# A change to a kernel

A Trainium2 kernel in raw Bass. Each change is traced through the code before it is run; then its result is given, and at the end why.

## The inputs

From the reference program:

~~~python
kernel_name = 'mk_pixart_resid_d1_seqx_r8_b65e8d'
~~~

The reference program's inputs, by name, type and shape:

~~~text
x: float32 [4, 512, 128]
ctx_1024: float32 [4, 77, 128]
condB_tau: float32 [4]
fside_BxS2_0: float32 [4, 77]
L0_xcond_Wq: float32 [128, 128]
L0_xcond_bq: float32 [128]
L0_xcond_Wk: float32 [128, 128]
L0_xcond_bk: float32 [128]
L0_xcond_Wv: float32 [128, 128]
L0_xcond_bv: float32 [128]
L0_xcond_Wo: float32 [128, 128]
L0_xcond_bo: float32 [128]
L0_ffn_expert_sel: float32 [64, 128]
L0_ffn_keys: float32 [64, 128, 128]
L0_ffn_values: float32 [64, 128, 128]
~~~

## The kernel

This version passes the check below. Parts that the changes do not touch are left out, as marked.

~~~python
from contextlib import ExitStack
import concourse.bass as bass
from concourse import mybir
F32 = mybir.dt.float32
BF16 = mybir.dt.bfloat16
F32R = mybir.dt.float32r
I32 = mybir.dt.int32
U32 = mybir.dt.uint32
ALU = mybir.AluOpType
ACT = mybir.ActivationFunctionType
AX = mybir.AxisListType
P = 128
B, L, D = 4, 512, 128
S = 77
H, E = 16, 8
HG = 4
NG = H // HG
R = HG * S
TR = R - 2 * P
RP = 2 * P + P // 2
UP = 5
NU = NG // 2 * UP
HR = HG * E
T = L // P
NT = B * T
NE, TOPK = 64, 4
GROUP = (2, 2)
# ... lines 28 to 47 left out
def block_kernel(nc, x, ctx_in, tau, fside, Wq, bq, Wk, bk, Wv, bv, Wo, bo, esel, keys, values, out, xs, ys):
    xf = x.rearrange("b l d -> (b l) d")
    of = out.rearrange("b l d -> (b l) d")
    with ExitStack() as stack:
        def sb(name, shape, dt=F32):
            return stack.enter_context(nc.sbuf_tensor(name, shape, dt))
        def sem(name):
            return stack.enter_context(nc.semaphore(name))
        x_sb = sb("x_sb", [P, NT, D])
        x1_sb = x_sb
        xn2_sb = sb("xn2_sb", [P, NT, D])
        keys_sb = sb("keys_sb", [P, NE, P])
        vals_sb = sb("vals_sb", [P, NE, D])
        wT = sb("wT", [P, 4, D])
        selT = sb("selT", [P, NE])
        bq_col = sb("bq_col", [P, 1])
        bkS = sb("bkS", [3 * HR, NG])
        bv_bc = sb("bv_bc", [P, D])
        bo_bc = sb("bo_bc", [P, D])
        tau_bc = sb("tau_bc", [P, B])
        K3 = sb("K3", [P, NG, B, S], F32R)
        vt = sb("vt", [P, B, 3, D])
        Vx = [sb(f"Vb{k}", [P, NU * OC + PC - VC]) for k in range(2)]
        Vb = [z[:, 0:NU * OC].rearrange("p (v c) -> p v c", c=OC) for z in Vx]
        ident = sb("ident", [P, P])
# ... lines 73 to 84 left out
        pflt = sb("pflt", [P, 5])
        hrow = sb("hrow", [P, HG])
        hmask = sb("hmask", [P, HG])
        isd0 = sb("isd0", [P, 1])
        isd = sb("isd", [P, 1])
        rm = sb("rm", [P, 3])
# ... lines 91 to 94 left out
        mhalf = sb("mhalf", [P, T])
# ... lines 96 to 98 left out
        ve1 = sb("ve1", [P, T])
        rs1 = sb("rs1", [P, T])
        nm1 = sb("nm1", [P, T])
        nmean1 = sb("nmean1", [P, T])
# ... lines 103 to 106 left out
        qs = [sb(f"qs{k}", [P, NG, L], F32R) for k in range(2)]
        Ks = [sb(f"Ks{k}", [P, NG, R], F32R) for k in range(2)]
# ... lines 109 to 111 left out
        PT = [sb(f"PT{k}", [P, NU, L]) for k in range(2)]
# ... lines 113 to 117 left out
        ve2 = sb("ve2", [P, T])
        rs2 = sb("rs2", [P, T])
        nm2 = sb("nm2", [P, T])
        nmean2 = sb("nmean2", [P, T])
# ... lines 122 to 154 left out
        pt0 = PT[0][:].rearrange("p v l -> p (v l)")
        pt1 = PT[1][:].rearrange("p v l -> p (v l)")
        o = 0
        w_nat = pt1[:, o:o + 4 * D].rearrange("p (j d) -> p j d", d=D)
        o += 4 * D
        ctx_nat = pt1[0:S, o:o + B * D].rearrange("p (b d) -> p b d", b=B)
        o += B * D
        sel_nat = pt1[0:NE, o:o + D]
# ... lines 163 to 172 stand in the diff
        prods = [[z.rearrange("p (t k e) -> p t k e", k=TOPK, e=NE) for z in (late if n == B - 1 else early)]
                 for n in range(B)]
        free = [pt0[:, t * TOPK * D:(t + 1) * TOPK * D] for t in range(8)]
        for z in qs:
# ... lines 177 to 183 left out
        xT, ve, hT = room[4:6], room[9:11], (room[8], room[11])
# ... lines 185 to 187 left out
        psA = stack.enter_context(nc.psum_tensor("psA", [P, NG, 512], F32))
        psB = [stack.enter_context(nc.psum_tensor(f"psB{k}", [P, 512], F32)) for k in range(2)]
# ... lines 190 to 203 stand in the diff
        ones_set = sem("ones_set")
        zero_set = sem("zero_set")
        ctxT_zeroed = sem("ctxT_zeroed")
# ... lines 207 to 216 stand in the diff
        hmask_set = sem("hmask_set")
        rm_set = sem("rm_set")
        iota_set = sem("iota_set")
        wT_ps = sem("wT_ps")
# ... lines 221 to 232 stand in the diff
        kT_ps = sem("kT_ps")
        kTf_set = sem("kTf_set")
        k3h_set = sem("k3h_set")
        k3_set = sem("k3_set")
        delta_set = sem("delta_set")
        v_ps = sem("v_ps")
        vt_sb = sem("vt_sb")
        vb_set = sem("vb_set")
        den_set = sem("den_set")
# ... lines 242 to 244 left out
        ln1_rstd = sem("ln1_rstd")
        xn1_ready = sem("xn1_ready")
# ... lines 247 to 252 left out
        rden_done = sem("rden_done")
        isd0_set = sem("isd0_set")
# ... lines 255 to 262 stand in the diff
        ve_done = sem("ve_done")
        ve2_done = sem("ve2_done")
# ... lines 265 to 279 left out
        ln2_rstd = sem("ln2_rstd")
        xn2_done = sem("xn2_done")
# ... lines 282 to 293 left out
        nm1_done = sem("nm1_done")
        nm2_done = sem("nm2_done")
# ... lines 296 to 339 left out
        def store_rows(sp, m, k):
            sp.wait_ge(g_y_sb, at(m, 1))
            sp.dma_start(ys[bass.ds(at(m) * (CH * P), CH * P), :].rearrange("(p a) d -> p a d", p=P),
                         yb[k].rearrange("p (a d) -> p a d", a=CH)).then_inc(y_out[k], 16)
        @block.sync
# ... lines 345 to 359 stand in the diff
            for j in range(half):
                sp.dma_start(xs[j * zr:(j + 1) * zr, :].rearrange("(p r) d -> p (r d)", p=P), zero[:]).then_inc(zeroed[0], 16)
            sp.dma_start(keys_sb[:], keys.rearrange("e d k -> d e k")).then_inc(k_in, 16)
            sp.dma_start(vals_sb[:], values.rearrange("e k v -> k e v")).then_inc(v_in, 16)
            for j in range(half, TILE0[-1] * RW // zr):
                sp.dma_start(xs[j * zr:(j + 1) * zr, :].rearrange("(p r) d -> p (r d)", p=P), zero[:]).then_inc(zeroed[1], 16)
            def next_rows(m, after):
                sp.wait_ge(g_xT_ps, at(m, 2))
                load_rows(sp, (m[0], m[1] + UN + 1), after)
            second = TILE0[1] // CT
            sp.wait_ge(scattered[0], 16 * TG[0] * TOPK)
            sp.wait_ge(etab_done, 1)
# ... lines 372 to 393 left out
            with sp.Fori(0, NT // 2) as r:
                t0 = r * 2
                for k in range(2):
                    sp.wait_ge(acc_done, t0 * TOPK + (k + 1) * TOPK)
                    sp.dma_start(of[bass.ds((t0 + k) * P, P), :], ot[k]).then_inc(o_out[k], 16)
            for k in range(2):
                sp.wait_ge(o_out[k], 16 * NT // 2)
# ... lines 401 to 406 stand in the diff
            g.iota(pidx[:], pattern=[[0, 1]], base=0, channel_multiplier=1).then_inc(iota_set, 1)
            g.iota(iota_e[:], pattern=[[1, NE]], base=0, channel_multiplier=0,
# ... lines 409 to 413 left out
            g.memset(mhalf[:], -0.5).then_inc(small_set, 1)
            pool.wait_ge(ones_set, 3)
            g.affine_select(out=ident[:], in_=onesf[:], pattern=[[-1, P]], compare_op=ALU.is_equal, fill=0.0,
# ... lines 417 to 423 stand in the diff
            eye = ident[:].rearrange("p (g c) -> p g () c", g=NG)
            g.tensor_copy(selq[:, :, 0:2, :], eye.broadcast_to([P, NG, 2, HR])).then_inc(selq_set, 1)
# ... lines 426 to 471 stand in the diff
            scatters = []
            def scatter(count):
                for _ in range(min(count, len(scatters))):
                    j = scatters.pop(0)
                    g.indirect_dma_start(out=xs[:, :], out_offset=bass.IndirectOffsetOnAxis(ap=slots[:, j:j + 1], axis=0),
                                         in_=xn2_sb[:, j // TOPK, :], in_offset=None).then_inc(scattered[j // (TG[0] * TOPK)], 16)
            def take_slots(n):
                pool.wait_ge(slots_done, n + 1)
                pool.wait_ge(xn2_done, n + 1)
                pool.wait_ge(zeroed[POOL[n]], 16 * CAP[POOL[n]] * RW // (P * ZW))
                scatters.extend(n * T * TOPK + j for j in range(T * TOPK))
            def spread_values(b):
                pool.wait_ge(vt_sb, b + 1)
# ... lines 485 to 487 left out
                for p in range(NG // 2):
                    for a in range(2):
                        cols = slice((p + 2 * a) * HR, (p + 2 * a + 1) * HR)
                        v0, tail = UP * p + 2 * a, UP * p + UP - 1
                        g.tensor_tensor(vb[:, v0:v0 + 2, a * VC:a * VC + HR].rearrange("p c (h e) -> p c h e", h=HG),
                                        vt[:, b, 0:2, cols].rearrange("p c (h e) -> p c h e", h=HG),
                                        vmask[:, 0:2, :].rearrange("p c h -> p c h ()").broadcast_to([P, 2, HG, E]),
                                        ALU.mult)
                        ins = g.tensor_tensor(vb[:, tail:tail + 1, a * VC:a * VC + HR].rearrange("p c (h e) -> p c h e", h=HG),
                                              vt[:, b, 2:3, cols].rearrange("p c (h e) -> p c h e", h=HG),
# ... lines 498 to 518 stand in the diff
            pool.wait_ge(vb_zeroed, 2)
            for vb in Vb:
                for p in range(NG // 2):
                    for a in range(2):
                        v0, tail = UP * p + 2 * a, UP * p + UP - 1
# ... lines 524 to 537 stand in the diff
            rstd2(0)
            spread_values(2)
            spread_keys(3, 1)
# ... lines 541 to 564 left out
        @block.scalar
# ... lines 566 to 577 stand in the diff
                    ins = a.activation(dst[:, t, :], src[:, n * T + t, :], ACT.Identity, bias=nm[:, t:t + 1], scale=rs[:, t:t + 1])
                ins.then_inc(done, 1)
            def norm1(n):
                if n:
                    act.wait_ge(xnT_ps, n)
# ... lines 583 to 593 stand in the diff
                    act.wait_ge(q_ps, n)
                a.copy(xnT[:], psA[:, NG - 1, :]).then_inc(xnT_sb, 1)
            def copy_q(n):
# ... lines 597 to 599 left out
                a.activation(qh[:], psA[:, 2, :], ACT.Identity, bias=bq_col[:, 0:1]).then_inc(qh_sb, 1)
            def copy_stack(n, k, g0, g1):
                act.wait_ge(isd0_set, 2)
                for gi in range(g0, g1):
                    act.wait_ge(stack_ps, NG * n + gi + 1)
                    a.activation(qs[k][:, gi, :], psA[:, gi, :], ACT.Identity, bias=isd0[:, 0:1]).then_inc(stack_sb, 1)
# ... lines 606 to 609 left out
            def exps(n, k, v0, v1):
                for v in range(v0, v1):
                    act.wait_ge(b_ps, NU * n + v + 1)
                    a.activation(PT[0][:, v, :], psB[v % 2][:], ACT.Exp, scale=SCALE).then_inc(exp_done, 1)
            def copy_aT(n):
# ... lines 615 to 617 left out
                a.copy(aT[:], psO[:]).then_inc(aT_sb, 1)
            def copy_xn2T(n):
                act.wait_ge(xn2T_ps, n + 1)
                a.copy(xn2Ts[n], turned[n][:, 0:L]).then_inc(xn2T_sb, 1)
            def exp_logits(n):
                act.wait_ge(lg_ps, n + 1)
                if n:
# ... lines 625 to 635 stand in the diff
            for n in range(B):
                k = n % 2
                more = n + 1 < B
# ... lines 639 to 644 stand in the diff
                if n:
# ... lines 646 to 720 left out
        def _(dve):
# ... lines 722 to 729 left out
            v.tensor_copy(pflt[:, 0:4], pint[:, 0:4]).then_inc(pflt_set, 1)
            dve.wait_ge(pflt_set, 1)
            v.tensor_scalar(isd[:], pflt[:, 3:4], float(HG), None, ALU.is_equal).then_inc(isd_set, 1)
            v.memset(isd0[0:3 * HR], 0.0).then_inc(isd0_set, 1)
            v.tensor_scalar(isd0[3 * HR:P], pflt[3 * HR:P, 3:4], float(HG), None, ALU.is_equal).then_inc(isd0_set, 1)
# ... lines 735 to 744 stand in the diff
                ins.then_inc(stats, 1)
            def ln_aggr(n, st, mv, nmean, ve, stats, aggr, eps):
# ... lines 747 to 752 left out
                v.tensor_scalar(ve[:], mv[:, :, 1:2].rearrange("p t a -> p (t a)"), EPS, None, ALU.add).then_inc(eps, 1)
            def x_tile(n, t):
                return x_sb[:, bass.ds(n * T + t, 1), :].rearrange("p a d -> p (a d)")
# ... lines 756 to 762 stand in the diff
                ln_aggr(n, st1, mv1, nmean1, ve1, ln1_stats, ln1_aggr, ve_done)
            def low_q(n):
                dve.wait_ge(qh_sb, n + 1)
                if n:
                    dve.wait_ge(stack_ps, NG * n)
                v.scalar_tensor_tensor(out=ql[:], in0=psA[:, 2, :], scalar=bq_col[:, 0:1], in1=qh[:].bitcast(F32),
                                       op0=ALU.add, op1=ALU.subtract).then_inc(ql_sb, 1)
            def maxima(n, k, u0, u1):
                for u in range(u0, u1):
                    t, p = u // 2, u % 2
                    dve.wait_ge(a_ps, 2 * T * n + u + 1)
                    v.tensor_reduce(mx[k][:, t, 8 * p:8 * p + 8].rearrange("p (a h) -> p a h", a=2),
                                    psA[:, 2 * p:2 * p + 2, 0:R].rearrange("p a (h s) -> p a h s", h=HG),
                                    AX.X, ALU.max).then_inc(max_done, 1)
# ... lines 777 to 942 left out
            norm1_stats(0)
            dve.wait_ge(wkT_ps, 1)
            v.tensor_copy(wkS, psB[1][:, 0:D].rearrange("p (g c) -> p g () c", g=NG).broadcast_to([P, NG, 3, HR])
# ... lines 946 to 1003 stand in the diff
            residual(0)
            norm2_stats(0)
            maxima(2, 0, 0, 4)
# ... lines 1007 to 1107 left out
            for t in range(NT):
# ... lines 1109 to 1111 left out
                for c in range(TOPK):
# ... lines 1113 to 1116 left out
                    v.scalar_tensor_tensor(out=ot[t % 2], in0=gb[t][:, c, :], scalar=gates[:, j:j + 1],
                                           in1=prev, op0=ALU.mult, op1=ALU.add).then_inc(acc_done, 1)
# ... lines 1119 to 1145 stand in the diff
                for t in range(T):
                    ins = t_.transpose(dst[:, t * P:(t + 1) * P], src[:, t, :], ident[:])
                ins.then_inc(done, 1)
            def turn_xn1(n):
                pe.wait_ge(xn1_ready, n + 1)
                if n:
                    pe.wait_ge(max_done, 2 * T * n)
                transposes(xn1, psA[:, NG - 1, :], xnT_ps)
            def project_q(n):
                pe.wait_ge(xnT_sb, n + 1)
                t_.matmul(psA[:, 2, :], wT[:, 0, :], xnT[:], start=True, stop=True).then_inc(q_ps, 1)
            def stack_q(n, k):
# ... lines 1158 to 1160 left out
                for gi in range(NG):
                    t_.matmul(psA[:, gi, :], selq[:, gi, 0:4].rearrange("p r c -> p (r c)"), qh[:], start=True, stop=False)
                    t_.matmul(psA[:, gi, :], selq[:, gi, 2:6].rearrange("p r c -> p (r c)"), ql[:], start=False, stop=True
# ... lines 1164 to 1172 stand in the diff
                for gi in range(2 * p, 2 * p + 2):
                    ins = t_.matmul(psA[:, gi, 0:R], qs[k][:, gi, t * P:(t + 1) * P], Ks[k][:, gi, 0:R],
                                    start=True, stop=True)
# ... lines 1176 to 1181 stand in the diff
                    ins = t_.transpose(mTp[:, t * P:(t + 1) * P],
                                       negm[:, t * NG:(t + 1) * NG, :].rearrange("p g j -> p (g j)"), identb[:])
                ins.then_inc(mT_ps, 1)
            def scores(n, k, v0, v1):
                for v in range(v0, v1):
                    p, j = v // UP, v % UP
# ... lines 1188 to 1193 stand in the diff
                        t_.matmul(psB[v % 2][:], Ks[k][:, g, c * P:(c + 1) * P], qs[k][:, g, :], start=True, stop=True
                                  ).then_inc(b_ps, 1)
# ... lines 1196 to 1199 left out
            def attend(n, v):
                p, j = v // UP, v % UP
                if v == 0:
# ... lines 1203 to 1208 stand in the diff
                vx = Vx[n % 2][:, v * OC:(v + 1) * OC]
                cols = bass.AP(vx.tensor, vx.offset, [list(vx.ap[0]), [VC, 2], [1, PC]])
# ... lines 1211 to 1245 left out
            def count(n):
# ... lines 1247 to 1257 left out
            def turn_table(i):
                pe.wait_ge(ej_done, i + 1)
                if i:
# ... lines 1261 to 1294 stand in the diff
                shift_rows(n)
                if more:
                    turn_xn1(n + 1)
                if n >= 2:
                    count(n - 2)
                if more:
                    project_q(n + 1)
# ... lines 1302 to 1308 stand in the diff
                if n:
                    project_out(n - 1)
                scores(n, k, 2, 3)
                attend(n, 0)
                turn = 4 if n == 2 else 2
# ... lines 1314 to 1319 stand in the diff
                        turn_xn2(n - 1)
                    if 0 < n < B - 1 and u == turn + 1:
# ... lines 1322 to 1385 left out
            def step(m, arrived):
                base, off = m
# ... lines 1388 to 1425 left out
~~~

## The check

Each version is built for the chip and then run in the instruction-level simulator with its race detector on. The run must end, and the outputs must be finite and agree with the reference within bounds. A version can fail by a data race, a semaphore race, a deadlock, NaN or inf, wrong values, a read of memory that it has not written, or a refusal by the build. The simulator fills memory that was never written with NaN and refuses most reads of bytes that still belong to an earlier tile.

## Change 1, to the kernel above

~~~diff
--- before.py
+++ after.py
@@ -163,10 +163,10 @@
         o += D
         KTf = pt1[:, o:o + NG * B * S].rearrange("p (g r) -> p g r", g=NG)
         o += NG * B * S
-        tau_rep, delta_bc, dl, d3 = [pt1[:, o + j * B * S:o + (j + 1) * B * S] for j in range(4)]
+        delta_bc, dl, d3 = [pt1[:, o + j * B * S:o + (j + 1) * B * S] for j in range(1, 4)]
         wkS = pt1[:, o + 5 * B * S:o + 5 * B * S + NG * 3 * HR].rearrange("p (g r c) -> p g r c", g=NG, r=3)
         dh = pt1[:, o + 4 * B * S:o + 5 * B * S].bitcast(F32R)
-        ctxT = pt0[:, 0:B * RP].rearrange("p (b r) -> p b r", b=B)
+        ctxT = xn2_sb[:].rearrange("p t d -> p (t d)")[:, 0:B * RP].rearrange("p (b r) -> p b r", b=B)
         xn2Ts = [aT[:]] * 2 + [pt1[:, (NU - 3) * L:(NU - 2) * L]] * 2
         early = [pt1[:, j * CH * P:(j + 1) * CH * P] for j in (NU - 2, NU - 1)]
         late = [xn1[:].rearrange("p t d -> p (t d)"), xnT[:]]
@@ -190,14 +190,15 @@
         psO = stack.enter_context(nc.psum_tensor("psO", [P, 512], F32))
         psM = stack.enter_context(nc.psum_tensor("psM", [P, 512], F32))
         mTp = psM[:, 0:256].bitcast(BF16)
+        first_keys = [psA[:, g, 0:S] for g in range(NG - 1)] + [psO[:, 0:S]]
         ops = psO[:].rearrange("p (a c) -> p a c", c=PC)
         cnts = [psA[:, 0], psA[:, 0], psA[:, 0], psA[:, 3]]
         tabs = [psA[0:1, 1], psA[0:1, 2]]
         turned = [psM] * 2 + [psA[:, 3]] * 2
         lgs = [psM] * 2 + [psA[:, 2]] * 2
-        x0_in, x_in, k_in, v_in = sem("x0_in"), sem("x_in"), sem("k_in"), sem("v_in")
-        w_in = sem("w_in")
-        b_in = sem("b_in")
+        x0_in, x1_in, x_in, k_in, v_in = sem("x0_in"), sem("x1_in"), sem("x_in"), sem("k_in"), sem("v_in")
+        kc_in, wq_in, wvo_in = sem("kc_in"), sem("wq_in"), sem("wvo_in")
+        b_in, delta_in = sem("b_in"), sem("delta_in")
         late_in = sem("late_in")
         zeroed = [sem(f"zeroed{g}") for g in range(len(GROUP))]
         scattered = [sem(f"scattered{g}") for g in range(len(GROUP))]
@@ -207,10 +208,8 @@
         kb_zeroed = sem("kb_zeroed")
         negm_zeroed = sem("negm_zeroed")
         ident_set = sem("ident_set")
-        identb_set = sem("identb_set")
-        tri_set = sem("tri_set")
         small_set = sem("small_set")
-        vm0_set = sem("vm0_set")
+        vm_set = sem("vm_set")
         vmask_set = sem("vmask_set")
         pint_set = sem("pint_set")
         pflt_set = sem("pflt_set")
@@ -221,12 +220,12 @@
         wT_sb = sem("wT_sb")
         ctxT_ps = sem("ctxT_ps")
         ctxT_sb = sem("ctxT_sb")
+        ctxR_sb = sem("ctxR_sb")
         selT_ps = sem("selT_ps")
         selT_sb = sem("selT_sb")
         wkT_ps = sem("wkT_ps")
         wkS_set = sem("wkS_set")
         isd_set = sem("isd_set")
-        tau_set = sem("tau_set")
         dh_set = sem("dh_set")
         dl_set = sem("dl_set")
         d3_set = sem("d3_set")
@@ -255,8 +254,6 @@
         selq_zeroed = sem("selq_zeroed")
         selq_set = sem("selq_set")
         vb_zeroed = sem("vb_zeroed")
-        vm1_set = sem("vm1_set")
-        vm2_set = sem("vm2_set")
         ql_sb = sem("ql_sb")
         kb_ready = sem("kb_ready")
         mT_sb = sem("mT_sb")
@@ -345,15 +342,17 @@
         def _(sp):
             xv = xf.rearrange("(t p) d -> p t d", p=P)
             sp.dma_start(x_sb[:, 0:T], xv[:, 0:T]).then_inc(x0_in, 16)
-            sp.dma_start(w_nat[:, 1], Wk).then_inc(w_in, 16)
-            sp.dma_start(ctx_nat, ctx_in.rearrange("b s d -> s b d")).then_inc(w_in, 16)
-            for j, w in ((0, Wq), (2, Wv), (3, Wo)):
-                sp.dma_start(w_nat[:, j], w).then_inc(w_in, 16)
-            sp.dma_start(x_sb[:, T:NT], xv[:, T:NT]).then_inc(x_in, 16)
+            sp.dma_start(w_nat[:, 1], Wk).then_inc(kc_in, 16)
+            sp.dma_start(ctx_nat, ctx_in.rearrange("b s d -> s b d")).then_inc(kc_in, 16)
+            sp.dma_start(w_nat[:, 0], Wq).then_inc(wq_in, 16)
+            for j, w in ((2, Wv), (3, Wo)):
+                sp.dma_start(w_nat[:, j], w).then_inc(wvo_in, 16)
+            sp.dma_start(x_sb[:, T:2 * T], xv[:, T:2 * T]).then_inc(x1_in, 16)
             sp.dma_start(sel_nat, esel).then_inc(late_in, 16)
             with nc.allow_non_contiguous_dma(reason="broadcast rows, small"):
                 sp.dma_start(bv_bc[:], bv.rearrange("(a d) -> a d", a=1).broadcast_to([P, D])).then_inc(late_in, 16)
                 sp.dma_start(bo_bc[:], bo.rearrange("(a d) -> a d", a=1).broadcast_to([P, D])).then_inc(late_in, 16)
+            sp.dma_start(x_sb[:, 2 * T:NT], xv[:, 2 * T:NT]).then_inc(x_in, 16)
             sp.wait_ge(zero_set, 1)
             zr = P * ZW
             half = CAP[0] * RW // zr
@@ -401,6 +400,22 @@
         @block.gpsimd
         def _(pool):
             g = nc.gpsimd
+            def rstd(n, nmean, ve, rs, nm, eps, done, nm_done):
+                pool.wait_ge(eps, n + 1)
+                g.tensor_tensor(rs[:], ve[:], mhalf[:], ALU.pow).then_inc(done, 1)
+                pool.wait_ge(done, n + 1)
+                g.tensor_tensor(nm[:], nmean[:], rs[:], ALU.mult).then_inc(nm_done, 1)
+            def rstd1(n):
+                if n:
+                    pool.wait_ge(xn1_ready, n)
+                rstd(n, nmean1, ve1, rs1, nm1, ve_done, ln1_rstd, nm1_done)
+            def rstd2(n):
+                if n:
+                    pool.wait_ge(xn2_done, n)
+                rstd(n, nmean2, ve2, rs2, nm2, ve2_done, ln2_rstd, nm2_done)
+            def head_norm():
+                pool.wait_ge(small_set, 1)
+                rstd1(0)
             g.memset(onesf[:], 1.0).then_inc(ones_set, 1)
             g.memset(onev[:], 1.0).then_inc(ones_set, 1)
             g.memset(onesb[:], 1.0).then_inc(ones_set, 1)
@@ -417,7 +432,7 @@
                             base=0, channel_multiplier=1).then_inc(ident_set, 1)
             g.memset(ctxT[:, :, R:RP], 0.0).then_inc(ctxT_zeroed, 1)
             g.affine_select(out=identb[:], in_=onesb[:], pattern=[[-1, P]], compare_op=ALU.is_equal, fill=0.0,
-                            base=0, channel_multiplier=1).then_inc(identb_set, 1)
+                            base=0, channel_multiplier=1).then_inc(ident_set, 1)
             g.memset(selq[:].bitcast(F32), 0.0).then_inc(selq_zeroed, 1)
             pool.wait_ge(ident_set, 1)
             pool.wait_ge(selq_zeroed, 1)
@@ -426,46 +441,38 @@
             g.tensor_copy(selq[:, :, 4:5, :], eye).then_inc(selq_set, 1)
             for k in range(2):
                 g.memset(KsT[k][:].bitcast(F32), 0.0).then_inc(kb_zeroed, 1)
+            head_norm()
             g.memset(negm[:], 0.0).then_inc(negm_zeroed, 1)
             pool.wait_ge(negm_zeroed, 1)
             g.memset(negm[:, :, 2 * HG:2 * HG + 2], 1.0).then_inc(negm_zeroed, 1)
             g.affine_select(out=tri[:], in_=onesb[:], pattern=[[1, P]], compare_op=ALU.is_gt, fill=0.0,
-                            base=0, channel_multiplier=-1).then_inc(tri_set, 1)
+                            base=0, channel_multiplier=-1).then_inc(ident_set, 1)
             g.memset(zeros64[:], 0.0).then_inc(small_set, 1)
             for i in range(len(GROUP)):
                 g.memset(gbase[:, i:i + 1], float(TILE0[i])).then_inc(small_set, 1)
             def spread_keys(n, k):
                 pool.wait_ge(k3_set, 2 if n else 1)
-                pool.wait_ge(delta_set, 1)
+                pool.wait_ge(delta_set, 2 if n else 1)
                 pool.wait_ge(hmask_set, 2)
                 if n >= 2:
                     pool.wait_ge(b_ps, NU * (n - 1))
+                else:
+                    pool.wait_ge(kb_zeroed, 2)
                 for gi in range(NG):
-                    g.tensor_tensor(Ks[k][:, gi, 0:R].rearrange("p (h s) -> p h s", h=HG),
-                                    K3[:, gi, n:n + 1, :].bitcast(F32).broadcast_to([P, HG, S]),
-                                    hmask[:].rearrange("p h -> p h ()").broadcast_to([P, HG, S]), ALU.mult)
+                    ins = g.tensor_tensor(Ks[k][:, gi, 0:R].rearrange("p (h s) -> p h s", h=HG),
+                                          K3[:, gi, n:n + 1, :].bitcast(F32).broadcast_to([P, HG, S]),
+                                          hmask[:].rearrange("p h -> p h ()").broadcast_to([P, HG, S]), ALU.mult)
+                    if gi % 2:
+                        ins.then_inc(kb_ready, 1)
                 for a in range(2):
                     ins = g.tensor_tensor(KsT[k][:].rearrange("p (a b) c -> p a b c", a=2)[:, a, :, 64 * a:64 * a + TR],
                                           K3[:].rearrange("p (a b) n s -> p a b n s", a=2)[:, a, :, n, S - TR:S].bitcast(F32),
                                           hmask[:, HG - 1:HG].rearrange("p h -> p h ()").broadcast_to([P, NG // 2, TR]),
                                           ALU.mult)
                 ins.then_inc(kb_ready, 1)
-            def rstd(n, nmean, ve, rs, nm, eps, done, nm_done):
-                pool.wait_ge(eps, n + 1)
-                g.tensor_tensor(rs[:], ve[:], mhalf[:], ALU.pow).then_inc(done, 1)
-                pool.wait_ge(done, n + 1)
-                g.tensor_tensor(nm[:], nmean[:], rs[:], ALU.mult).then_inc(nm_done, 1)
-            def rstd1(n):
-                if n:
-                    pool.wait_ge(xn1_ready, n)
-                rstd(n, nmean1, ve1, rs1, nm1, ve_done, ln1_rstd, nm1_done)
-            def rstd2(n):
-                if n:
-                    pool.wait_ge(xn2_done, n)
-                rstd(n, nmean2, ve2, rs2, nm2, ve2_done, ln2_rstd, nm2_done)
             def add_bo(n):
                 pool.wait_ge(xn1_ready, n + 1)
-                pool.wait_ge(late_in, 16 * 4)
+                pool.wait_ge(late_in, 16 * 3)
                 g.tensor_tensor(x_sb[:, n * T:(n + 1) * T, :], x_sb[:, n * T:(n + 1) * T, :],
                                 bo_bc[:].rearrange("p d -> p () d").broadcast_to([P, T, D]), ALU.add
                                 ).then_inc(xb_ready, 1)
@@ -498,21 +505,21 @@
                                               vmask[:, 2 + a:3 + a, :].rearrange("p c h -> p c h ()"
                                                                                  ).broadcast_to([P, 1, HG, E]), ALU.mult)
                 ins.then_inc(vb_set, 1)
-            pool.wait_ge(small_set, 2 + len(GROUP))
-            rstd1(0)
             g.affine_select(out=vm0[:], in_=onev[:], pattern=[[P, 3], [-S, HG]], compare_op=ALU.is_ge, fill=0.0,
-                            base=0, channel_multiplier=1).then_inc(vm0_set, 1)
+                            base=0, channel_multiplier=1).then_inc(vm_set, 1)
             g.affine_select(out=vm1[:], in_=onev[:, 0, :], pattern=[[-S, HG]], compare_op=ALU.is_ge, fill=0.0,
-                            base=P + P // 2, channel_multiplier=1).then_inc(vm1_set, 1)
-            pool.wait_ge(vm0_set, 1)
+                            base=P + P // 2, channel_multiplier=1).then_inc(vm_set, 1)
+            pool.wait_ge(vm_set, 1)
             g.affine_select(out=vmask[:, 0:3], in_=vm0[:], pattern=[[-P, 3], [S, HG]], compare_op=ALU.is_ge, fill=0.0,
                             base=S - 1, channel_multiplier=-1).then_inc(vmask_set, 1)
-            pool.wait_ge(vm1_set, 1)
+            pool.wait_ge(vm_set, 2)
             g.affine_select(out=vm2[:], in_=vm1[:], pattern=[[S, HG]], compare_op=ALU.is_ge, fill=0.0,
-                            base=S - 1 - P - P // 2, channel_multiplier=-1).then_inc(vm2_set, 1)
-            pool.wait_ge(vm2_set, 1)
+                            base=S - 1 - P - P // 2, channel_multiplier=-1).then_inc(vm_set, 1)
+            pool.wait_ge(vm_set, 3)
             g.affine_select(out=vmask[:, 3], in_=vm2[:], pattern=[[0, HG]], compare_op=ALU.is_ge, fill=0.0,
                             base=-(P // 2), channel_multiplier=1).then_inc(vmask_set, 1)
+            spread_keys(0, 0)
+            rstd1(1)
             for vb in Vx:
                 g.memset(vb[:], 0.0).then_inc(vb_zeroed, 1)
             pool.wait_ge(vmask_set, 2)
@@ -524,14 +531,12 @@
                         c0 = a * VC + HR
                         g.tensor_copy(vb[:, v0:v0 + 2, c0:c0 + HG], vmask[:, 0:2, :]).then_inc(den_set, 1)
                         g.tensor_copy(vb[:, tail:tail + 1, c0:c0 + HG], vmask[:, 2 + a:3 + a, :]).then_inc(den_set, 1)
-            spread_keys(0, 0)
             add_bo(0)
             spread_values(0)
-            rstd1(1)
             spread_keys(1, 1)
             add_bo(1)
+            rstd1(2)
             spread_values(1)
-            rstd1(2)
             spread_keys(2, 0)
             rstd1(3)
             add_bo(2)
@@ -566,12 +571,12 @@
         def _(act):
             a = nc.scalar
             with nc.allow_non_contiguous_dma(reason="bias columns and broadcast rows, small"):
+                act.dma_start(tau_bc[:], tau.rearrange("(a d) -> a d", a=1).broadcast_to([P, B])).then_inc(b_in, 16)
                 for r in range(3):
                     act.dma_start(bkS[r * HR:(r + 1) * HR, :], bk.rearrange("(g p) -> p g", p=HR)).then_inc(b_in, 16)
-                act.dma_start(tau_bc[:], tau.rearrange("(a d) -> a d", a=1).broadcast_to([P, B])).then_inc(b_in, 16)
-                act.dma_start(delta_bc.rearrange("p (b s) -> p b s", b=B),
-                              fside.rearrange("(a b) s -> a b s", a=1).broadcast_to([P, B, S])).then_inc(b_in, 16)
-                act.dma_start(bq_col[:], bq.rearrange("(p a) -> p a", a=1)).then_inc(late_in, 16)
+                act.dma_start(bq_col[:], bq.rearrange("(p a) -> p a", a=1)).then_inc(b_in, 16)
+                act.dma_start(delta_bc[3 * HR:P].rearrange("p (b s) -> p b s", b=B),
+                              fside.rearrange("(a b) s -> a b s", a=1).broadcast_to([HR, B, S])).then_inc(delta_in, 16)
             def norm(n, src, dst, rs, nm, ready, done):
                 act.wait_ge(ready, n + 1)
                 for t in range(T):
@@ -583,11 +588,11 @@
                 norm(n, x_sb, xn1, rs1, nm1, nm1_done, xn1_ready)
             def norm2(n):
                 norm(n, x1_sb, xn2_sb[:, n * T:(n + 1) * T], rs2, nm2, nm2_done, xn2_done)
+            act.wait_ge(delta_in, 16)
+            a.copy(dh[3 * HR:P], delta_bc[3 * HR:P]).then_inc(dh_set, 1)
             norm1(0)
             act.wait_ge(wT_ps, 1)
             a.copy(wT[:, 0], psB[0][:, 0:D]).then_inc(wT_sb, 1)
-            a.copy(wT[:, 2:4].rearrange("p j d -> p (j d)"), psB[0][:, 2 * D:4 * D]).then_inc(wT_sb, 1)
-            act.wait_ge(late_in, 16 * 4)
             def copy_xnT(n):
                 act.wait_ge(xnT_ps, n + 1)
                 if n:
@@ -625,11 +630,19 @@
                     act.wait_ge(w_done, n)
                 a.activation(ex[:].rearrange("p t e -> p (t e)"), lgs[n][:, 0:T * NE], ACT.Exp,
                              scale=-1.0).then_inc(ex_done, 1)
-            act.wait_ge(kTf_set, NG)
-            for b0, b1 in ((0, 1), (1, B)):
+            def high_keys(i, b0, b1):
+                act.wait_ge(kTf_set, NG * (i + 1))
                 a.copy(K3[0:3 * HR, :, b0:b1].rearrange("p g b s -> p g (b s)"), KTf[0:3 * HR, :, b0 * S:b1 * S]
                        ).then_inc(k3h_set, 1)
+            high_keys(0, 0, 1)
             copy_xnT(0)
+            act.wait_ge(ctxT_ps, 1)
+            a.copy(ctxT[:, :, S:R].rearrange("p b (h s) -> p b h s", h=HG - 1),
+                   psM[:, 0:B * S].rearrange("p (b s) -> p b () s", b=B).broadcast_to([P, B, HG - 1, S])
+                   ).then_inc(ctxR_sb, 1)
+            act.wait_ge(wT_ps, 2)
+            a.copy(wT[:, 2:4].rearrange("p j d -> p (j d)"), psA[:, 1, 0:2 * D]).then_inc(wT_sb, 1)
+            act.wait_ge(b_in, 16 * 5)
             copy_q(0)
             copy_stack(0, 0, 0, NG)
             norm1(1)
@@ -639,6 +652,8 @@
                 if more:
                     copy_xnT(n + 1)
                 copy_shifts(n, k, 0)
+                if n == 0:
+                    high_keys(1, 1, B)
                 if more:
                     copy_q(n + 1)
                 copy_shifts(n, k, 1)
@@ -735,10 +750,6 @@
             v.tensor_scalar(rm[:, 0:1], pflt[:, 1:2], float(2 * HG), None, ALU.is_equal).then_inc(rm_set, 1)
             v.tensor_scalar(rm[:, 1:2], pflt[:, 1:2], float(2 * HG + 1), None, ALU.is_equal).then_inc(rm_set, 1)
             v.tensor_scalar(rm[:, 2:3], pflt[:, 0:1], 0.0, None, ALU.is_equal).then_inc(rm_set, 1)
-            v.tensor_scalar(hmask[0:3 * HR], hrow[0:3 * HR], pflt[0:3 * HR, 0:1], None, ALU.is_equal).then_inc(hmask_set, 1)
-            dve.wait_ge(isd_set, 1)
-            v.tensor_scalar(hmask[3 * HR:P], hrow[3 * HR:P], pflt[3 * HR:P, 2:3], isd[3 * HR:P, 0:1], ALU.is_equal,
-                            ALU.max).then_inc(hmask_set, 1)
             def ln_stats(n, src, st, stats):
                 for t in range(T):
                     ins = v.bn_stats(st[:, t, :], src(n, t))
@@ -756,7 +767,7 @@
             def x1_tile(n, t):
                 return x1_sb[:, bass.ds(n * T + t, 1), :].rearrange("p a d -> p (a d)")
             def norm1_stats(n):
-                dve.wait_ge(x_in if n else x0_in, 16)
+                dve.wait_ge((x0_in, x1_in, x_in, x_in)[n], 16)
                 ln_stats(n, x_tile, st1, ln1_stats)
                 if n:
                     dve.wait_ge(nm1_done, n)
@@ -946,58 +957,79 @@
                           ).then_inc(wkS_set, 1)
             dve.wait_ge(ctxT_ps, 1)
             v.tensor_copy(ctxT[:, :, 0:S], psM[:, 0:B * S].rearrange("p (b s) -> p b s", b=B)).then_inc(ctxT_sb, 1)
-            v.tensor_copy(ctxT[:, :, S:R].rearrange("p b (h s) -> p b h s", h=HG - 1),
-                          psM[:, 0:B * S].rearrange("p (b s) -> p b () s", b=B).broadcast_to([P, B, HG - 1, S])
-                          ).then_inc(ctxT_sb, 1)
             dve.wait_ge(b_in, 16 * 5)
-            v.tensor_copy(tau_rep.rearrange("p (b s) -> p b s", b=B),
-                          tau_bc[:].rearrange("p b -> p b ()").broadcast_to([P, B, S])).then_inc(tau_set, 1)
-            dve.wait_ge(tau_set, 1)
-            for gi in range(NG):
-                dve.wait_ge(kT_ps, gi + 1)
-                v.scalar_tensor_tensor(out=KTf[0:3 * HR, gi, :], in0=psA[0:3 * HR, gi, 0:B * S], scalar=bkS[:, gi:gi + 1],
-                                       in1=tau_rep[0:3 * HR], op0=ALU.add, op1=ALU.mult).then_inc(kTf_set, 1)
+            def scaled_keys(i, gi, b0, b1, place):
+                dve.wait_ge(kT_ps, NG + (gi // 2 + 1) * 2 if i else gi + 1)
+                v.scalar_tensor_tensor(out=KTf[0:3 * HR, gi, b0 * S:b1 * S].rearrange("p (b s) -> p b s", s=S),
+                                       in0=place[0:3 * HR].rearrange("p (b s) -> p b s", s=S), scalar=bkS[:, gi:gi + 1],
+                                       in1=tau_bc[0:3 * HR, b0:b1].rearrange("p b -> p b ()").broadcast_to([3 * HR, b1 - b0, S]),
+                                       op0=ALU.add, op1=ALU.mult).then_inc(kTf_set, 1)
             lastb = slice(3 * HR, P)
-            v.tensor_copy(dh[lastb], delta_bc[lastb]).then_inc(dh_set, 1)
-            dve.wait_ge(dh_set, 1)
-            v.tensor_tensor(dl[lastb], delta_bc[lastb], dh[lastb].bitcast(F32), ALU.subtract).then_inc(dl_set, 1)
-            dve.wait_ge(dl_set, 1)
-            dve.wait_ge(rm_set, 3)
-            v.tensor_scalar(d3[lastb], dl[lastb], rm[lastb, 1:2], rm[lastb, 2:3], ALU.mult, ALU.add).then_inc(d3_set, 1)
-            dve.wait_ge(d3_set, 1)
-            for gi in range(NG):
-                ins = v.scalar_tensor_tensor(out=K3[lastb, gi].rearrange("p b s -> p (b s)"), in0=dh[lastb].bitcast(F32),
-                                             scalar=rm[lastb, 0:1], in1=d3[lastb], op0=ALU.mult, op1=ALU.add)
-            ins.then_inc(delta_set, 1)
             lows = slice(HR, 2 * HR)
-            dve.wait_ge(kTf_set, NG)
-            for i, (b0, b1) in enumerate(((0, 1), (1, B))):
+            def split_delta(i, b0, b1):
+                c = slice(b0 * S, b1 * S)
+                dve.wait_ge(dh_set, 1)
+                v.tensor_tensor(dl[lastb, c], delta_bc[lastb, c], dh[lastb, c].bitcast(F32), ALU.subtract).then_inc(dl_set, 1)
+                dve.wait_ge(dl_set, i + 1)
+                dve.wait_ge(rm_set, 3)
+                v.tensor_scalar(d3[lastb, c], dl[lastb, c], rm[lastb, 1:2], rm[lastb, 2:3], ALU.mult, ALU.add).then_inc(d3_set, 1)
+            def delta_rows(i, b0, b1):
+                c = slice(b0 * S, b1 * S)
+                dve.wait_ge(d3_set, i + 1)
+                shape = [HR, NG, (b1 - b0) * S]
+                v.scalar_tensor_tensor(out=K3[lastb, :, b0:b1].rearrange("p g b s -> p g (b s)"),
+                                       in0=dh[lastb, c].bitcast(F32).rearrange("p c -> p () c").broadcast_to(shape),
+                                       scalar=rm[lastb, 0:1],
+                                       in1=d3[lastb, c].rearrange("p c -> p () c").broadcast_to(shape),
+                                       op0=ALU.mult, op1=ALU.add).then_inc(delta_set, 1)
+            def low_keys(i, b0, b1):
                 dve.wait_ge(k3h_set, i + 1)
                 k3 = K3[lows, :, b0:b1].rearrange("p g b s -> p g (b s)")
                 v.tensor_tensor(k3, KTf[lows, :, b0 * S:b1 * S], k3.bitcast(F32), ALU.subtract).then_inc(k3_set, 1)
-            dve.wait_ge(selT_ps, 1)
-            v.tensor_copy(selT[:], psO[:, 0:NE]).then_inc(selT_sb, 1)
+            for gi in range(NG):
+                scaled_keys(0, gi, 0, 1, first_keys[gi])
+            split_delta(0, 0, 1)
+            delta_rows(0, 0, 1)
+            v.tensor_scalar(hmask[0:3 * HR], hrow[0:3 * HR], pflt[0:3 * HR, 0:1], None, ALU.is_equal).then_inc(hmask_set, 1)
+            dve.wait_ge(isd_set, 1)
+            v.tensor_scalar(hmask[3 * HR:P], hrow[3 * HR:P], pflt[3 * HR:P, 2:3], isd[3 * HR:P, 0:1], ALU.is_equal,
+                            ALU.max).then_inc(hmask_set, 1)
+            low_keys(0, 0, 1)
+            norm1_stats(1)
+            split_delta(1, 1, B)
             low_q(0)
             def values(b):
                 dve.wait_ge(v_ps, b + 1)
-                v.tensor_tensor(vt[:, b], psB[b % 2][:, 0:3 * D].rearrange("p (c d) -> p c d", c=3),
+                v.tensor_tensor(vt[:, b], (psM if b else psO)[:, 0:3 * D].rearrange("p (c d) -> p c d", c=3),
                                 bv_bc[:].rearrange("p d -> p () d").broadcast_to([P, 3, D]), ALU.add
                                 ).then_inc(vt_sb, 1)
-            dve.wait_ge(late_in, 16 * 4)
-            norm1_stats(1)
-            values(0)
-            values(1)
+            rest = 3 * S
+            def other_keys(gi):
+                scaled_keys(1, gi, 1, B, psB[gi // 2][:, gi % 2 * 256:gi % 2 * 256 + rest])
+            for gi in range(2):
+                other_keys(gi)
+            delta_rows(1, 1, B)
             dve.wait_ge(negm_zeroed, 2)
             maxima(0, 0, 0, 2 * T)
             split_max(0, 0)
+            for gi in range(2, NG):
+                other_keys(gi)
+            dve.wait_ge(late_in, 16 * 3)
+            dve.wait_ge(selT_ps, 1)
+            values(0)
+            low_q(1)
+            low_keys(1, 1, B)
+            v.tensor_copy(selT[:], psO[:, 3 * D:3 * D + NE]).then_inc(selT_sb, 1)
+            norm1_stats(2)
+            maxima(1, 1, 0, 2)
+            values(1)
+            maxima(1, 1, 2, 4)
             values(2)
-            values(3)
-            norm1_stats(2)
-            low_q(1)
-            maxima(1, 1, 0, 4)
             normalise(0, 0)
             norm1_stats(3)
-            maxima(1, 1, 4, 2 * T)
+            maxima(1, 1, 4, 6)
+            values(3)
+            maxima(1, 1, 6, 2 * T)
             split_max(1, 1)
             normalise(0, 1)
             low_q(2)
@@ -1119,27 +1151,31 @@
         @block.tensor
         def _(pe):
             t_ = nc.tensor
-            pe.wait_ge(w_in, 16 * 5)
+            pe.wait_ge(kc_in, 16 * 2)
             pe.wait_ge(ident_set, 1)
             t_.transpose(psB[1][:, 0:D], w_nat[:, 1, :], ident[:]).then_inc(wkT_ps, 1)
             for b in range(B):
                 ins = t_.transpose(psM[:, b * S:(b + 1) * S], ctx_nat[:, b, :], ident[0:S, 0:S])
             ins.then_inc(ctxT_ps, 1)
-            for j in (0, 2, 3):
-                ins = t_.transpose(psB[0][:, j * D:(j + 1) * D], w_nat[:, j, :], ident[:])
-            ins.then_inc(wT_ps, 1)
+            pe.wait_ge(wq_in, 16)
+            t_.transpose(psB[0][:, 0:D], w_nat[:, 0, :], ident[:]).then_inc(wT_ps, 1)
+            def project_k(gi, b0, b1, place):
+                t_.matmul(place[0:3 * HR].rearrange("p (b s) -> p b s", s=S),
+                          wkS[:, gi].rearrange("p r c -> p (r c)"), ctxT[:, b0:b1, 0:S], start=True, stop=True
+                          ).then_inc(kT_ps, 1)
+            def other_keys(gi):
+                project_k(gi, 1, B, psB[gi // 2][:, gi % 2 * 256:gi % 2 * 256 + 3 * S])
             pe.wait_ge(wkS_set, 1)
             pe.wait_ge(ctxT_sb, 1)
             for gi in range(NG):
-                t_.matmul(psA[0:3 * HR, gi, 0:B * S].rearrange("p (b s) -> p b s", b=B),
-                          wkS[:, gi].rearrange("p r c -> p (r c)"), ctxT[:, :, 0:S], start=True, stop=True
-                          ).then_inc(kT_ps, 1)
+                project_k(gi, 0, 1, first_keys[gi])
             def project_v(b):
+                place = psM if b else psO
                 for c in range(2):
-                    t_.matmul(psB[b % 2][:, c * D:(c + 1) * D], ctxT[:, b, c * P:(c + 1) * P], wT[:, 2, :],
+                    t_.matmul(place[:, c * D:(c + 1) * D], ctxT[:, b, c * P:(c + 1) * P], wT[:, 2, :],
                               start=True, stop=True)
                 for a in range(2):
-                    ins = t_.matmul(psB[b % 2][64 * a:64 * a + 64, 2 * D:3 * D], ctxT[:, b, 2 * P:RP], wT[:, 2, :],
+                    ins = t_.matmul(place[64 * a:64 * a + 64, 2 * D:3 * D], ctxT[:, b, 2 * P:RP], wT[:, 2, :],
                                     start=True, stop=True)
                 ins.then_inc(v_ps, 1)
             def transposes(src, dst, done):
@@ -1164,9 +1200,8 @@
                               ).then_inc(stack_ps, 1)
             def scores_for_max(n, k, u):
                 t, p = u // 2, u % 2
-                if u == 0:
-                    pe.wait_ge(kb_ready, n + 1)
                 if u < 2:
+                    pe.wait_ge(kb_ready, 3 * n + u + 1)
                     pe.wait_ge(stack_sb, NG * n + 2 * p + 2)
                 else:
                     pe.wait_ge(max_done, 2 * T * n + u - 1)
@@ -1176,6 +1211,8 @@
                 ins.then_inc(a_ps, 1)
             def shift_rows(n):
                 pe.wait_ge(split_lo, n + 1)
+                if n == 1:
+                    pe.wait_ge(vt_sb, B)
                 if n >= 2:
                     pe.wait_ge(ex_done, n - 1)
                 for t in range(T):
@@ -1188,6 +1225,8 @@
                     g, c = p + 2 * (j // 2), j % 2
                     if j in (0, 2):
                         pe.wait_ge(mT_sb, NG * n + 2 * p + j // 2 + 1)
+                    if v == UP - 1:
+                        pe.wait_ge(kb_ready, 3 * n + 3)
                     if n or v >= 2:
                         pe.wait_ge(exp_done, NU * n + v - 1)
                     if j < UP - 1:
@@ -1203,6 +1242,10 @@
                     pe.wait_ge(vb_set, n + 1)
                     if n:
                         pe.wait_ge(aT_sb, n)
+                    else:
+                        pe.wait_ge(vt_sb, 1)
+                        pe.wait_ge(selT_sb, 1)
+                        pe.wait_ge(den_set, 4 * NG)
                 if v == UP:
                     pe.wait_ge(att_done, 2 * n + 1)
                 pe.wait_ge(exp_done, NU * n + v + 1)
@@ -1261,34 +1304,40 @@
                     pe.wait_ge(ex_done, B)
                 t_.matmul(tabs[i][:, 0:CAP[i]], ej[0:CAP[i], i:i + 1], ident[0:CAP[i], 0:CAP[i]],
                           start=True, stop=True).then_inc(ejT_ps, 1)
-            pe.wait_ge(late_in, 16 * 4)
-            t_.transpose(psO[:, 0:NE], sel_nat, ident[0:NE, 0:NE]).then_inc(selT_ps, 1)
+            turn_xn1(0)
+            pe.wait_ge(wvo_in, 16 * 2)
             pe.wait_ge(kTf_set, NG)
-            turn_xn1(0)
+            for j in (2, 3):
+                ins = t_.transpose(psA[:, 1, (j - 2) * D:(j - 1) * D], w_nat[:, j, :], ident[:])
+            ins.then_inc(wT_ps, 1)
+            pe.wait_ge(wT_sb, 1)
+            project_q(0)
+            for gi in range(2):
+                other_keys(gi)
+            pe.wait_ge(selq_set, 2)
             pe.wait_ge(wT_sb, 2)
-            project_q(0)
-            pe.wait_ge(ctxT_zeroed, 1)
-            pe.wait_ge(ctxT_sb, 2)
-            for b in range(2):
-                project_v(b)
-            pe.wait_ge(selq_set, 2)
             stack_q(0, 0)
-            def keep_busy(n, k, u, count):
+            def keep_busy(u, count, place):
                 for gi in range(count):
-                    t_.matmul(psO[:, 0:R], qs[k][0:3 * HR, gi, u // 2 * P:(u // 2 + 1) * P], Ks[k][0:3 * HR, gi, 0:R],
+                    t_.matmul(place[:, 0:R], qs[0][0:3 * HR, gi, u // 2 * P:(u // 2 + 1) * P], Ks[0][0:3 * HR, gi, 0:R],
                               start=True, stop=True)
+            other_keys(2)
             for u in range(2 * T):
                 scores_for_max(0, 0, u)
-                keep_busy(0, 0, u, 1)
-            for b in range(2, B):
-                pe.wait_ge(vt_sb, b - 1)
-                project_v(b)
-            pe.wait_ge(identb_set, 1)
-            pe.wait_ge(vt_sb, B)
+                if u == 0:
+                    other_keys(3)
+                    pe.wait_ge(ctxR_sb, 1)
+                    pe.wait_ge(ctxT_zeroed, 1)
+                elif u == 3:
+                    project_v(0)
+                elif u == 5:
+                    pe.wait_ge(late_in, 16 * 3)
+                    t_.transpose(psO[:, 3 * D:3 * D + NE], sel_nat, ident[0:NE, 0:NE]).then_inc(selT_ps, 1)
+                else:
+                    keep_busy(u, 1, psM)
+            pe.wait_ge(ident_set, 2)
             pe.wait_ge(kb_zeroed, 2)
-            pe.wait_ge(selT_sb, 1)
-            pe.wait_ge(tri_set, 1)
-            pe.wait_ge(den_set, 4 * NG)
+            pe.wait_ge(ident_set, 3)
             for n in range(B):
                 k = n % 2
                 more = n + 1 < B
@@ -1302,7 +1351,9 @@
                 if n:
                     turn_a(n - 1)
                 else:
-                    keep_busy(0, 0, 0, 4)
+                    keep_busy(0, 4, psA[:, 0])
+                if n == 0:
+                    pe.wait_ge(kTf_set, 2 * NG)
                 scores(n, k, 0, 2)
                 if more:
                     stack_q(n + 1, 1 - k)
@@ -1314,6 +1365,12 @@
                 for u in range(2 * T):
                     if more:
                         scores_for_max(n + 1, 1 - k, u)
+                    if n == 0 and u in (1, 3, 5):
+                        b = (u + 1) // 2
+                        pe.wait_ge(mT_sb, NG)
+                        if b > 1:
+                            pe.wait_ge(vt_sb, b)
+                        project_v(b)
                     if 3 + u < NU:
                         scores(n, k, 3 + u, 4 + u)
                     if 0 < n < B - 1 and u == turn:
~~~

### Trace

1. The hunks in order.
 - tau_rep dropped; delta_bc, dl and d3 keep their places in pt1; ctxT moves from pt0 to xn2_sb.
 - first_keys (psA banks 0 to 2, psO); the DMA semaphores are split into x1_in, kc_in, wq_in, wvo_in and delta_in.
 - identb_set and tri_set fold into ident_set; vm0/1/2 fold into vm_set; ctxR_sb is added.
 - SP: loads regrouped, x in three parts.
 - Pool: rstd1(0) earlier; kb_ready rises three times per batch; spread_keys(0,0) and the rstd1 calls are reordered.
 - Act: bq_col now on b_in, delta only on partitions 96 to 127; Act makes dh, the repeated ctxT columns and wT[2:4], and high_keys is split.
 - DVE: keys for batch 0 first, batches 1 to 3 later; values read psO or psM; the order changes.
 - PE: project_k split, project_v moved into the loops, keep_busy given a place.

2. Does ctxT fit and live long enough? B*RP = 4*320 = 1280 columns of NT*D = 2048. Columns 0:S come from DVE, S:R from Act, R:RP from the Pool memset. PE waits `ctxT_sb` 1, `ctxR_sb` 1 and `ctxT_zeroed` 1 before project_v(0). The next writer of xn2_sb is norm2(0), whose input follows project_out(0), issued at n=1. The last ctxT read is project_v(3) at n=0, u=5. The Trainium skill (TensorE page) says matmuls start and complete in program order, so the chain PE, DVE, Pool, Act orders the overwrite.

3. Can Act and DVE read psM together? Both wait only `ctxT_ps` 1, and the PSUM page counts two readers of one bank as a collision. Act's read follows copy_xnT(0), which waits xnT_ps 1. PE issues turn_xn1(0) after `pe.wait_ge(ctxT_sb, 1)`, so DVE's read is over. keep_busy first writes psM at u=1, after the ctxR_sb wait at u=0.

4. psA in the head. The first keys use banks 0, 1, 2 and psO; turn_xn1(0) writes bank 3, so it needs no wait on them. Bank 1 (Wv, Wo) and bank 2 (q) are written after `kTf_set` NG. stack_q(0) rewrites bank 1 after wT_sb 2. Bank 2 is read by copy_q(0), then by low_q(0), which waits qh_sb 1. The waits at the head of stack_q are left out and unchanged.

5. psB. Bank 0 held Wq, released by wT_sb 1 before other_keys(0); bank 1 held Wk, released by wkS_set. kT_ps is 4 after the first round, 6 after gi 0 and 1, 8 after gi 2 and 3. DVE's `NG + (gi // 2 + 1) * 2` gives 6, 6, 8, 8, so it reads a bank only after both writes into it. scores(0) rewrites psB after `kTf_set` 8. Each half is one start/stop matmul, so clearing the bank's bits costs nothing.

6. psO. first_keys[3] is read by kTf_set 4. project_v(0) writes 0:384 at u=3, selT 384:448 at u=5. DVE waits selT_ps 1 before values(0), so PE's write and DVE's read do not meet. attend(0,0) waits vt_sb 1 and selT_sb 1 before writing psO.

7. psM in loop n=0. shift_rows(0) fills mTp; project_v(1) at u=1 waits `mT_sb` 4. The body of copy_shifts is left out; scores waits for up to NG*n+4, which fits four increments per batch. b=2 waits vt_sb 2, b=3 waits vt_sb 3, shift_rows(1) waits vt_sb 4. No overwrite precedes its read.

8. Do those waits lock? DVE runs maxima(1) for u 0,1, values(1), u 2,3, values(2), normalise(0,0), norm1_stats(3), u 4,5, values(3), u 6,7. PE at u=2 needs max_done 9 and at u=3 10, both before values(1). project_v(2) then needs vt_sb 2, met by values(1), whose v_ps 2 came at u=1. u=4 needs max_done 11 and u=5 12, met before normalise. project_v(3) needs values(2), fed at u=3. u=6 needs 13, after normalise(0,0), which depends on the first half of attend; the attend calls in that loop are left out, but scores at u=5 already reaches v=8. norm1_stats(3) needs nm1_done 3 from rstd1(2), which needs ve_done 3 from norm1_stats(2), earlier on DVE. This closes.

9. The Pool line. head_norm waits small_set 1 for mhalf, the first of its four increments, then ve_done 1 from norm1_stats(0). spread_keys(0,0) needs k3_set 1, delta_set 1 and hmask_set 2, all ahead of norm1_stats(1) on DVE. rstd1(1) then needs ve_done 2 and xn1_ready 1. Does DVE wait on later Pool work? `negm_zeroed` 2 comes after head_norm only. values(0) does not need Pool. spread_values(0) needs values(0); spread_keys(1,1) needs low_keys(1), which needs k3h_set 2. Act's high_keys(1) waits kTf_set 8, which DVE gives after split_max(0) and before low_q(1). low_q(1) needs copy_q(1), issued after high_keys(1). No cycle.

10. kb_ready. The increments come at gi=1, gi=3 and the KsT write: 3n+1, 3n+2, 3n+3. u=0 reads gi 0,1 and u=1 reads gi 2,3; v=4 waits 3n+3, and v=9 comes later. keep_busy uses gi 0 before that, and gi 0 to 3 after u=1. spread_keys(2,0) waits b_ps 10, after those PE reads.

11. Merged semaphores. ident_set rises ident, identb, tri from one engine; PE waits 1, 2, 3 in that order. vm_set rises vm0, vm1, vm2; waits 1, 2, 3 match. The Pool cores are not a barrier to each other, but each producer is waited for by semaphore. b_in has tau, three bkS and bq_col: 5*16 = 80. late_in has sel, bv, bo: 48, waited as 16*3 in all printed places. Waits on these in left-out lines cannot be seen.

12. Operands. dh, dl, d3 and K3[lastb] all sit on partitions 96 to 127; KTf and K3 in low_keys both start at 32. delta_rows' shape [32, 4, 77 or 231] matches its output. dh on partitions 96 up comes from the DMA'd delta_bc rows only, and only those rows are read. tau_bc broadcast replaces tau_rep with the same product. norm1_stats picks x0_in, x1_in, x_in, x_in, which match column ranges 0:T, T:2T, 2T:NT.

13. KTf in pt1 now lives into n=0. exps write PT[0]; the printed users of pt1 (xn2Ts for n of 2 and up, early products) come later. wkS ends near column 4308 of 5120. A left-out user of pt1 cannot be checked.

14. No fault stands. The riskiest access is Act's new read of psM beside DVE's, closed by `pe.wait_ge(ctxT_sb, 1)` ahead of turn_xn1(0). The next is psM's reuse by project_v, closed by the vt_sb and mT_sb waits. The forecast is a pass, with the left-out lines as the remaining doubt.

Verdict before the run: it passes the check (chance of passing: 77 in 100).

### Result

The version passed the check. It also gave the right result on a Trainium2 chip.

## Why change 1 passed

A near version failed with a data race:

~~~text
PsumBankConflict: PSUM bank conflict (core 0): DVE READ(psA) and the earlier PE WRITE(psA) both use PSUM bank 0, partitions 0-31, and nothing orders them: the earlier instruction is PE instruction #10 and engine DVE is only synchronized with PE instructions through #7.
Prior Instruction I-3727 :  PE Matmult out=[dt.float32@psA_set+231:[[2048, 96], [1, 77]]] in=[dt.float32@xn2_sb_set:[[2048, 128], [1, 77]], dt.float32@PT1_set+4212:[[5120, 128], [1, 96]]] start_tensor_calc=True stop_tensor_calc=True tile_size=(128, 128) tile_position=(0, 0)  update:S[kT_ps]++1
[cut]
~~~

From that version to this one (the hunks that bear on the fault; one other is left out):

~~~diff
--- before.py
+++ after.py
@@ -191,4 +191,5 @@
         psM = stack.enter_context(nc.psum_tensor("psM", [P, 512], F32))
         mTp = psM[:, 0:256].bitcast(BF16)
+        first_keys = [psA[:, g, 0:S] for g in range(NG - 1)] + [psO[:, 0:S]]
         ops = psO[:].rearrange("p (a c) -> p a c", c=PC)
         cnts = [psA[:, 0], psA[:, 0], psA[:, 0], psA[:, 3]]
@@ -959,5 +960,5 @@
             dve.wait_ge(b_in, 16 * 5)
             def scaled_keys(i, gi, b0, b1, place):
-                dve.wait_ge(kT_ps, NG * i + gi + 1)
+                dve.wait_ge(kT_ps, NG + (gi // 2 + 1) * 2 if i else gi + 1)
                 v.scalar_tensor_tensor(out=KTf[0:3 * HR, gi, b0 * S:b1 * S].rearrange("p (b s) -> p b s", s=S),
                                        in0=place[0:3 * HR].rearrange("p (b s) -> p b s", s=S), scalar=bkS[:, gi:gi + 1],
@@ -987,5 +988,5 @@
                 v.tensor_tensor(k3, KTf[lows, :, b0 * S:b1 * S], k3.bitcast(F32), ALU.subtract).then_inc(k3_set, 1)
             for gi in range(NG):
-                scaled_keys(0, gi, 0, 1, psA[:, 0, gi * S:(gi + 1) * S])
+                scaled_keys(0, gi, 0, 1, first_keys[gi])
             split_delta(0, 0, 1)
             delta_rows(0, 0, 1)
@@ -1015,8 +1016,8 @@
                 other_keys(gi)
             dve.wait_ge(late_in, 16 * 3)
+            dve.wait_ge(selT_ps, 1)
             values(0)
             low_q(1)
             low_keys(1, 1, B)
-            dve.wait_ge(selT_ps, 1)
             v.tensor_copy(selT[:], psO[:, 3 * D:3 * D + NE]).then_inc(selT_sb, 1)
             norm1_stats(2)
@@ -1168,9 +1169,5 @@
             pe.wait_ge(ctxT_sb, 1)
             for gi in range(NG):
-                project_k(gi, 0, 1, psA[:, 0, gi * S:(gi + 1) * S])
-            pe.wait_ge(wvo_in, 16 * 2)
-            for j in (2, 3):
-                ins = t_.transpose(psA[:, 1, (j - 2) * D:(j - 1) * D], w_nat[:, j, :], ident[:])
-            ins.then_inc(wT_ps, 1)
+                project_k(gi, 0, 1, first_keys[gi])
             def project_v(b):
                 place = psM if b else psO
@@ -1309,4 +1306,9 @@
                           start=True, stop=True).then_inc(ejT_ps, 1)
             turn_xn1(0)
+            pe.wait_ge(wvo_in, 16 * 2)
+            pe.wait_ge(kTf_set, NG)
+            for j in (2, 3):
+                ins = t_.transpose(psA[:, 1, (j - 2) * D:(j - 1) * D], w_nat[:, j, :], ident[:])
+            ins.then_inc(wT_ps, 1)
             pe.wait_ge(wT_sb, 1)
             project_q(0)
~~~

The easiest place to break is the head's first round of keys. PE writes four products while DVE drains each one as soon as `gi + 1` is counted on kT_ps. The PSUM page (Trainium skill) says two engines touching one bank and quadrant at once collide, whatever the columns.

Here `first_keys = [psA[:, g, 0:S] for g in range(NG - 1)] + [psO[:, 0:S]]` gives each product its own bank, so an early read meets no later write.

The near version put all four at `psA[:, 0, gi * S:(gi + 1) * S]`. Its message names the write at psA+231 = 3*77, which is gi = 3, PE #10, in bank 0. DVE was synchronized only through #7. Counting one Wk transpose, four ctx transposes and one Wq transpose, #7 is gi = 0, so the reader is likely `scaled_keys(0, 0, ...)` after kT_ps 1.

The same rule shapes three sibling lines. psB holds two products per bank, so DVE waits 6, 6, 8, 8. psO takes the selT transpose, so `dve.wait_ge(selT_ps, 1)` precedes values(0). Bank 1 now holds a key, so the Wv and Wo transposes wait `kTf_set` NG. No run isolates those three.

The trace in hindsight. The forecast was right. Steps 5 and 6 did most to decide it: they close bank sharing in psB and psO. Step 4 lists the four separate banks but never asks what sharing one would do, and step 14 ranks psM highest instead, so the main risk is closed only in part.

Step 9 is false at "values(0) does not need Pool": project_v(0) follows `pe.wait_ge(ctxT_zeroed, 1)` and, at u=3, scores that wait on kb_ready, both raised by Pool. The Pool work concerned precedes spread_values(0), so no cycle follows.

The recounted sums hold: 1280, 2048, 4308, 80, 48 and the max_done values. Steps 4, 7, 8, 11 and 13 leaned on left-out lines; the pass settles these doubts for the simulator, and the chip run gave the right result.

To carry over. When products drained one at a time by another engine are packed into PSUM, check by bank and quadrant that each read waits for the last write into that bank, that the next write into that bank waits for the read, or that each product has its own bank.
